# A change to a kernel

A Trainium2 kernel in raw Bass. Each change is traced through the code before it is run; then its result is given, and at the end why.

## The inputs

From the reference program:

~~~python
kernel_name = 'mk_early_fusion_embed_d1_tok_img512_r4_3cd7f2'
~~~

The reference program's inputs, by name, type and shape:

~~~text
x: float32 [8, 3, 224, 224]
x_txt: int32 [8, 512]
L0_tok_w: float32 [128, 768]
L0_tok_b: float32 [128]
L0_txt_w: float32 [50257, 128]
L0_attn_Wqkv: float32 [128, 384]
L0_attn_Wpos: float32 [128, 128]
L0_attn_u_bias: float32 [8, 16]
L0_attn_v_bias: float32 [8, 16]
L0_attn_Wproj: float32 [128, 128]
L0_attn_bproj: float32 [128]
L0_ffn_fc1_w: float32 [512, 128]
L0_ffn_fc1_b: float32 [512]
L0_ffn_fc2_w: float32 [64, 512]
L0_ffn_fc2_b: float32 [64]
~~~

## The kernel

This version passes the check below. Parts that the changes do not touch are left out, as marked.

~~~python
from contextlib import ExitStack
import concourse.bass as bass
from concourse import mybir
F32 = mybir.dt.float32
BF16 = mybir.dt.bfloat16
I32 = mybir.dt.int32
ALU = mybir.AluOpType
ACT = mybir.ActivationFunctionType
AXIS_X = mybir.AxisListType.X
BATCH = 8
CH = 128
HEADS = 8
DH = CH // HEADS
IMG = 196
TXT = 512
SEQ = IMG + TXT
TILES = 6
TP = SEQ // TILES
HALF = SEQ // 2
KP = 6
HID = 512
LOW = CH // 2
EPS = 1e-5
SCALE = DH**-0.5
GROUP = 4
ROWS = 120
STEPS = 6
SLOTS = 6
# ... lines 29 to 34 stand in the diff
    return min(ROWS, SEQ - t * ROWS)
class Tally:
    def __init__(self, sem, per, before=0):
        self.sem, self.per, self.before, self.n = sem, per, before, 0
    def start(self, it):
        self.base, self.n = it * self.per + self.before, 0
    def inc(self, instruction):
        instruction.then_inc(self.sem, 1)
# ... lines 43 to 46 left out
def alone(eng):
    eng.nop(nofuse=True)
def tiles3(ap, width):
    return ap[:, :, 0:3 * width].rearrange("p a (b c) -> p a b c", b=3)
def spread(ap, n):
    return ap.unsqueeze(2).broadcast_to([ap.shape[0], ap.shape[1], n])
def spread_to(ap, shape, axis):
    return ap.unsqueeze(axis).broadcast_to(shape)
SIDE = {"emb": 1, "emb_turn": 2, "norm_turn": 2, "proj": 4, "v": 2, "heads": 3, "back": 2, "out": 2,
        "low": 1, "fc1": 4, "fc2": 1}
# ... lines 57 to 66 stand in the diff
THIRDS_B = UNITS * THIRDS_U
LAG = 2
PV_FROM = 2
COLS = 2 * ROWS
PAIR = 2
# ... lines 72 to 77 stand in the diff
AT_OUT = (17, 18)
AT_V = (20, 21)
AT_EMB = 22
AT_EMB_TURN = (24, 25)
AT_LOW = 28
# ... lines 83 to 92 stand in the diff
def count(b, per, n):
    value = b * per + n
    return None if isinstance(value, int) and value <= 0 else value
def exists(b, n=0, per=1):
# ... lines 97 to 105 stand in the diff
        def sb(name, shape, dt=F32):
            return ctx.enter_context(nc.sbuf_tensor("s_" + name, shape, dt))
        def psum(name, shape, dt=F32):
            return ctx.enter_context(nc.psum_tensor(name, shape, dt))
# ... lines 110 to 118 stand in the diff
        shifted = [sb(f"shifted{i}", [ROWS, GROUP, SEQ]) for i in range(SHIFT_RING)]
        top = sb("top", [ROWS, GROUP])
        probs_t = [sb(f"probs_t{i}", [128, GROUP, TILES, COLS]) for i in range(2)]
# ... lines 122 to 128 stand in the diff
        fc2_t = sb("fc2_t", [128, CHUNKS, LOW])
        fc2_b = sb("fc2_b", [TP, LOW])
        w_up = sb("w_up", [LOW, HID])
        minus_half = sb("minus_half", [TP, TILES])
        early = probs_t[1][:].rearrange("p h j n -> p (h j n)")
        pe_t = early[:, 0:SEQ]
# ... lines 135 to 144 stand in the diff
        normed_t = sb("normed_t", [CH, SEQ])
        heads_all = sb("heads", [128, TILES, CH])
# ... lines 147 to 153 stand in the diff
        inv = sb("inv", [TP, 4 * GROUP])
        fin_total, fin_mean, fin_var, fin_rstd = (sb(f"fin_{x}", [TP, TILES]) for x in
                                                  ("total", "mean", "var", "rstd"))
# ... lines 157 to 163 left out
        ps_pos = psum("ps_pos", [128, 2, 512])
        ps_key = psum("ps_key", [128, 2, 512])
        ps_turn = psum("ps_turn", [128, 2, 512])
        ps_out = psum("ps_out", [128, 512])
# ... lines 168 to 183 stand in the diff
        pos_read = sem("pos_read")
        key_scored = sem("key_scored")
        summed = sem("summed")
        lowered = sem("lowered")
        turned = sem("turned")
        expd = sem("expd")
        weighed = sem("weighed")
        out_read = sem("out_read")
        filled = {job: sem(f"filled_{job}") for job in SIDE}
        emptied = {job: sem(f"emptied_{job}") for job in SIDE}
# ... lines 194 to 199 stand in the diff
        third_part = sem("third_part")
        v_spread = sem("v_spread")
        biased, fin_step, fin_centered, fin_squared, fin_var_ok, fin_rstd_ok, fin_normed = (sem(x) for x in (
            "biased", "fin_step", "fin_centered", "fin_squared", "fin_var_ok", "fin_rstd_ok", "fin_normed"))
        var_step = sem("var_step")
        low_ok, both_ok, activated, result_ok = (sem(x) for x in (
            "low_ok", "both_ok", "activated", "result_ok"))
        def reached(job, b, i=0):
            return count(b, SIDE[job], i + 1)
# ... lines 209 to 236 stand in the diff
                for half in range(2):
                    w = 2 * k + half
                    sp.wait_ge(pos_read, count(b, SLOTS_B, PAIR * (w + 1)))
                    alone(sp)
                    sp.dma_start(rows[:, PAIR * half:PAIR * (half + 1)], raw[w % RAW_RING][0:rows_of(t)]
                                 ).then_inc(raw_stored[w % RAW_RING], 16)
            def load_shifted(b, k):
                g, t = k // STEPS % UNITS, k % STEPS
                if (used := count(b, SLOTS_B, GROUP * (k - SHIFT_RING + 1))) is not None:
                    sp.wait_ge(turned, used)
                alone(sp)
                last = 2 * (k + (1 if t < STEPS - 1 else 0)) + 1
                for w in range(last - RAW_RING + 1, last + 1):
                    sp.wait_ge(raw_stored[w % RAW_RING], count(b, 16 * PAIRS_B // RAW_RING, 16 * (w // RAW_RING + 1)))
                    alone(sp)
                rows = dram["raw"][g, :, SEQ:SEQ * (SEQ + 1)].rearrange("h (n m) -> n h m", m=SEQ)
# ... lines 253 to 271 stand in the diff
                load_shifted(0, k)
            def batch(b):
                for k in range(STEPS_B):
                    if exists(b, (k + SHIFT_RING - 1) // STEPS, UNITS):
# ... lines 276 to 289 stand in the diff
            batch(BATCH - 2)
            batch(BATCH - 1)
        @block.gpsimd
        def _(pool):
            def gather(b):
                if (used := reached("emb", b - 1)) is not None:
                    pool.wait_ge(filled["emb"], used)
                alone(pool)
                pool.dma_start(patches[:], io["patches"][b]).then_inc(patches_in, 16)
                if (used := count(b, 16 * TILES, 0)) is not None:
                    pool.wait_ge(gathered, used)
# ... lines 301 to 307 stand in the diff
                    pool.indirect_dma_start(
# ... lines 309 to 326 stand in the diff
                    pool.wait_ge(weighed, used)
                alone(pool)
# ... lines 329 to 341 stand in the diff
                alone(pool)
                pool.dma_start(out[b].rearrange("(p j) c -> p j c", j=TILES), fin_h[:]
                               ).then_inc(result_stored, 16)
                pool.wait_ge(result_stored, count(b, 16, 16))
# ... lines 346 to 349 left out
            pool.memset(minus_half[:], -0.5).then_inc(presets, 1)
            gather(0)
            for i in range(RAW_RING):
# ... lines 353 to 387 stand in the diff
                if before:
                    store_result(b - 1)
            batch(0)
            with pool.Fori(1, BATCH - 2) as b:
# ... lines 392 to 398 stand in the diff
        @block.tensor
        def _(pe):
            side = {"emptied": None}
            def fill(job, b, i=0):
                if side["emptied"] is not None:
                    pe.wait_ge(*side["emptied"])
                side["emptied"] = (emptied[job], reached(job, b, i))
            def embed(b):
                fill("emb", b)
                pe.wait_ge(patches_in, count(b, 16, 16))
                for c in range(KP):
                    last = pe.matmul(ps_side[:, 0:IMG], tok_w[:, c, :], patches[:, c, :],
                                     start=(c == 0), stop=(c == KP - 1))
                last.then_inc(filled["emb"], 1)
            def turn_embedding(b, a):
                fill("emb_turn", b, a)
                pe.wait_ge(emptied["emb"], reached("emb", b))
                alone(pe)
                for i in range(3):
                    j = 3 * a + i
                    n = (IMG - j + TILES - 1) // TILES
                    last = pe.transpose(three(CH)[0:n, i, :], emb_t[:, j:IMG:TILES], ident[:])
                last.then_inc(filled["emb_turn"], 1)
            def turn_normed(b, a):
                fill("norm_turn", b, a)
                pe.wait_ge(normed_ok, count(b, 1, 1))
                for i in range(3):
                    last = pe.transpose(three(TP)[:, i, :], normed[:, 3 * a + i, :], ident[0:TP, 0:TP])
                last.then_inc(filled["norm_turn"], 1)
# ... lines 428 to 454 left out
            def project_out(b, a):
                fill("out", b, a)
                pe.wait_ge(emptied["back"], reached("back", b, 1))
                for i in range(3):
                    last = pe.matmul(three(CH)[0:TP, i, :], heads_n[:, 3 * a + i, :], w_proj[:],
                                     start=True, stop=True)
                last.then_inc(filled["out"], 1)
            def turn_low(b):
# ... lines 463 to 465 left out
                for s in range(LOWS):
                    last = pe.transpose(ps_side[0:LOW, s * TP:(s + 1) * TP], low[:, s, :], ident[0:TP, 0:TP])
# ... lines 468 to 473 left out
            def narrow(b, s):
# ... lines 475 to 477 left out
                for c in range(CHUNKS):
                    last = pe.matmul(ps_side[0:TP, s * LOW:(s + 1) * LOW], hidden[:, c, s * TP:(s + 1) * TP],
                                     fc2_t[:, c, :], start=(c == 0), stop=(c == CHUNKS - 1))
                if s == LOWS - 1:
# ... lines 482 to 506 stand in the diff
                t, hh = n // GROUP % STEPS, n % GROUP
                rows = rows_of(t)
                pe.wait_ge(lowered, count(b, SLOTS_B, n + 1))
                if (used := count(b, SLOTS_B, n)) is not None:
                    pe.wait_ge(expd, used)
                for j in range(TILES):
                    last = pe.transpose(tiles3(ps_turn, ROWS)[0:TP, j // 3, j % 3, 0:rows],
# ... lines 514 to 516 left out
            def weigh(b, m, j):
# ... lines 518 to 524 left out
                for hh in range(GROUP):
                    last = pe.matmul(ps_out[hh * VW:(hh + 1) * VW, 0:cols_], v_ones[u % UNITS][:, j, hh, :],
# ... lines 527 to 559 left out
            def batch(b):
                for n in range(SLOTS_B):
                    if exists(b, n // SLOTS_U + 1, UNITS):
                        score_positions(b, n + SLOTS_U)
# ... lines 564 to 588 stand in the diff
                if n in (1, 3):
                    turn_embedding(1, n // 2)
                if n in (20, 21):
# ... lines 592 to 615 left out
        def _(act):
            def bias_embedding(b):
                act.wait_ge(filled["emb"], reached("emb", b))
                if (used := reached("emb_turn", b - 1, 1)) is not None:
                    act.wait_ge(filled["emb_turn"], used)
                act.activation(emb_t[:], ps_side[:, 0:IMG], ACT.Identity,
# ... lines 622 to 632 stand in the diff
                    act.wait_ge(filled["proj"], used)
                if (used := count(b, 2, 0)) is not None:
                    act.wait_ge(filled["v"], used)
                act.activation(normed_t[:].rearrange("c (p a b) -> c a b p", a=2, b=3)[:, a], three(TP),
                               ACT.Copy).then_inc(emptied["norm_turn"], 1)
            def take_projection(b, i):
                act.wait_ge(filled["proj"], reached("proj", b, i))
                if i == 0:
                    act.wait_ge(filled["norm_turn"], reached("norm_turn", b, 1))
                m, a = i // 2, i % 2
# ... lines 643 to 659 stand in the diff
                    act.wait_ge(v_spread, used)
                act.activation(v_rows[:, 3 * a:3 * a + 3, :], three(CH)[0:TP], ACT.Copy
                               ).then_inc(emptied["v"], 1)
            def take_back(b, a):
                act.wait_ge(filled["back"], reached("back", b, a))
                act.activation(heads_n[:, 3 * a:3 * a + 3, :], three(TP), ACT.Copy).then_inc(emptied["back"], 1)
# ... lines 666 to 672 stand in the diff
                act.activation(low_t[:], ps_side[0:LOW, 0:LOWS * TP], ACT.Copy).then_inc(emptied["low"], 1)
            def gelu(b):
                act.wait_ge(emptied["fc1"], reached("fc1", b, 3))
                act.activation(hidden[:], hidden[:], ACT.Gelu).then_inc(activated, 1)
            def read_positions(b, n):
                w, t, hh = n // PAIR, n // GROUP % STEPS, n % PAIR
# ... lines 679 to 682 left out
                rows = rows_of(t)
                act.activation(raw[w % RAW_RING][0:rows, hh, 1:SEQ + 1].rearrange("p (a n) -> p a n", a=2),
                               ps_pos[0:rows, :, 0:HALF], ACT.Copy).then_inc(pos_read, 1)
            def exponentials(b, n):
                m, t, hh = n // THIRD, n // GROUP % STEPS, n % GROUP
                rows = rows_of(t)
# ... lines 689 to 692 left out
                at = t % 2 * ROWS
# ... lines 694 to 733 left out
            def batch(b):
                for n in range(SLOTS_B):
                    if exists(b, n // SLOTS_U + 1, UNITS):
# ... lines 737 to 765 stand in the diff
                    square(1)
                if n in (20, 21):
# ... lines 768 to 782 left out
        def _(dve):
            means = Tally(mean_step, 2)
            fin = Tally(fin_step, 8)
            def place_embedding(b, a):
                dve.wait_ge(gathered, count(b, 16 * TILES, 16 * TILES))
                dve.wait_ge(filled["emb_turn"], reached("emb_turn", b, a))
                whole = IMG // TILES
                if a == 0:
                    last = dve.tensor_copy(h[0:whole + 1, 0:3, :], three(CH)[0:whole + 1])
                else:
                    dve.tensor_copy(h[0:whole, 3:6, :], three(CH)[0:whole])
                    rest_tiles = IMG % TILES - 3
                    last = dve.tensor_copy(h[whole:whole + 1, 3:3 + rest_tiles, :],
                                           three(CH)[whole:whole + 1, 0:rest_tiles])
                last.then_inc(emptied["emb_turn"], 1)
            def means_of(b):
                means.start(b)
                dve.wait_ge(emptied["emb_turn"], reached("emb_turn", b, 1))
                m = means.inc(dve.reduce_sum(total[:], h[:], AXIS_X))
                dve.wait_ge(mean_step, m)
                means.inc(dve.tensor_scalar(mean[:], total[:], 1.0 / CH, None, ALU.mult))
# ... lines 804 to 838 stand in the diff
                dve.wait_ge(fin_step, m)
                dve.tensor_tensor(heads[:, 2 * c:2 * c + 2, :].rearrange("p j (x d) -> p (j x) d", d=DH),
                                  src[:, :, 0:DH], spread(inv[:], DH), ALU.mult).then_inc(emptied["heads"], 1)
            def add_projection(b, a):
                dve.wait_ge(biased, count(b, 1, 1))
                dve.wait_ge(filled["out"], reached("out", b, a))
                dve.tensor_tensor(fin_h[:, 3 * a:3 * a + 3, :], fin_h[:, 3 * a:3 * a + 3, :],
                                  three(CH)[0:TP], ALU.add).then_inc(emptied["out"], 1)
# ... lines 847 to 942 left out
                    result(b - 1)
            def batch(b):
# ... lines 945 to 967 stand in the diff
            batch(BATCH - 2)
            batch(BATCH - 1)
# ... lines 970 to 986 left out
    return np.stack([np.sin(ang), np.cos(ang)], axis=-1).reshape(SEQ, CH).T
def interpolation(np):
    pos = np.linspace(0.0, 1.0, CH, dtype=np.float32) * np.float32(LOW - 1)
    i0 = np.clip(np.floor(pos).astype(np.int32), 0, LOW - 2)
    w = pos - i0.astype(np.float32)
    m = np.zeros((CH, LOW), np.float32)
# ... lines 993 to 998 stand in the diff
    from concourse.bass_utils import run_bass_kernel_spmd
    x = np.asarray(inputs["x"])
# ... lines 1001 to 1005 left out
    arrays = {
        "patches": patches,
        "index": index.reshape(BATCH, TP, TILES),
        "table": np.asarray(inputs["L0_txt_w"]),
        "tok_w": np.asarray(inputs["L0_tok_w"]).T.reshape(KP, 128, CH).transpose(1, 0, 2),
# ... lines 1011 to 1018 stand in the diff
        "interp_t": interpolation(np),
        "fc1_t": np.asarray(inputs["L0_ffn_fc1_w"]).T,
# ... lines 1021 to 1026 left out
    io = {name: nc.dram_tensor(name, a.shape, mybir.dt.from_np(a.dtype), kind="ExternalInput").ap()
# ... lines 1028 to 1031 left out
~~~

## The check

Each version is built for the chip and then run in the instruction-level simulator with its race detector on. The run must end, and the outputs must be finite and agree with the reference within bounds. A version can fail by a data race, a semaphore race, a deadlock, NaN or inf, wrong values, a read of memory that it has not written, or a refusal by the build. The simulator fills memory that was never written with NaN and refuses most reads of bytes that still belong to an earlier tile. The race detector takes semaphore waits and drains, with what follows from them, as order. Queue order serves between TensorE's matmuls and transposes, except in the row-tile case below; on another engine it does not order a compute instruction's write after an earlier compute instruction's read, whatever the distance. It also counts as data races, when nothing orders them, two engines on one PSUM bank and 32-partition quadrant, reads included; two matmuls from different row tiles of one tiling mode into one bank and quadrant; and two Pool instructions in which different Q7 cores both read or both write the same 16 partitions, the cores being counted from each operand's start partition. A wait on an engine's compute instruction covers its earlier compute instructions. Most reads of SBUF or PSUM bytes last written under another tensor's name are refused, padding included.

## Change 1, to the kernel above

~~~diff
--- before.py
+++ after.py
@@ -29,6 +29,7 @@
 Q_PARTS = (0, 0, 0, 1, 1, 2)
 K_PARTS = (0, 1, 2, 0, 1, 0)
 PACKED = SLOTS * DH
+EXTRA = 3
 VW = 32
 UNITS = HEADS // GROUP
 def rows_of(t):
@@ -57,10 +58,11 @@
 HALF_TILES = TILES // 2
 CHUNKS = HID // 128
 LOWS = TILES // 2
-SPLITS = (0, 1, 2)
-SPLIT_QV, SPLIT_QU, SPLIT_K = SPLITS
+SPLITS = (0, 1)
+SPLIT_Q, SPLIT_K = SPLITS
 SLOTS_U = STEPS * GROUP
 SLOTS_B = UNITS * SLOTS_U
+HALF_Q = STEPS // 2 * ROWS
 STEPS_B = UNITS * STEPS
 THIRD = 2 * GROUP
 THIRDS_U = SLOTS_U // THIRD
@@ -72,6 +74,7 @@
 RAW_RING = 3
 PAIRS_B = SLOTS_B // PAIR
 SHIFT_RING = 3
+PRESETS = 1 + RAW_RING + 2 * UNITS
 AT_PROJ = (0, 1, 2, 3)
 AT_HEADS = (10, 11, 12)
 AT_BACK = (14, 15)
@@ -83,10 +86,10 @@
 AT_FC1 = (29, 30, 31, 32)
 AT_FC2 = (36, 37, 38)
 AT_NORM_TURN = (40, 41)
-AT_FIRST = (2, 5, 8)
-AT_REST = (3, 6, 9)
-AT_SECOND = (4, 7, 10)
-AT_LAST = (5, 8, 11)
+AT_FIRST = (2, 5)
+AT_REST = (3, 6)
+AT_SECOND = (4, 7)
+AT_LAST = (5, 8)
 AT_FIN_MEAN, AT_FIN_CENTER, AT_FIN_SQUARE, AT_FIN_VAR, AT_FIN_NORM, AT_FIN_LOW = 19, 20, 22, 23, 25, 26
 AT_GELU = 34
 AT_MEAN, AT_CENTER, AT_SQUARE, AT_VAR, AT_NORM = 27, 29, 30, 31, 34
@@ -97,9 +100,9 @@
     return not isinstance(b, int) or 0 <= b * per + n < BATCH * per
 def layer(nc, io, out):
     dram = {name: nc.dram_tensor("scratch_" + name, shape, dt, kind="Internal").ap() for name, shape, dt in (
-        ("h", (BATCH, TP, TILES * CH), F32),
-        ("qk", (BATCH, 3, 3, CH, SEQ), BF16),
+        ("qk", (BATCH, 2, 3, CH, SEQ), BF16),
         ("pos", (3, CH, SEQ), BF16),
+        ("bias", (3, HEADS, SEQ), BF16),
         ("raw", (UNITS, GROUP, SEQ * (SEQ + 1)), F32),
     )}
     with ExitStack() as ctx:
@@ -110,9 +113,8 @@
         def sem(name):
             return ctx.enter_context(nc.semaphore(name))
         ident = sb("ident", [128, 128])
-        pos_pack = sb("pos_pack", [PACKED, HEADS, SEQ], BF16)
-        qv_pack = [sb(f"qv_pack{g}", [PACKED, GROUP, SEQ], BF16) for g in range(UNITS)]
-        qu_pack = [sb(f"qu_pack{g}", [PACKED, GROUP, SEQ], BF16) for g in range(UNITS)]
+        pos_pack = sb("pos_pack", [PACKED + EXTRA, HEADS, SEQ], BF16)
+        q_pack = [sb(f"q_pack{g}", [PACKED + EXTRA, GROUP, SEQ], BF16) for g in range(UNITS)]
         k_pack = [sb(f"k_pack{g}", [PACKED, GROUP, SEQ], BF16) for g in range(UNITS)]
         v_ones = [sb(f"v_ones{g}", [TP, TILES, GROUP, VW]) for g in range(UNITS)]
         raw = [sb(f"raw{i}", [ROWS, PAIR, SEQ + 1]) for i in range(RAW_RING)]
@@ -122,7 +124,7 @@
         out_t = [sb(f"out_t{g}", [128, SEQ]) for g in range(UNITS)]
         tok_w = sb("tok_w", [128, KP, CH])
         w_qkv = sb("w_qkv", [CH, 3 * CH])
-        cols = sb("cols", [CH, 3])
+        cols = sb("cols", [CH, 2])
         w_proj = sb("w_proj", [CH, CH])
         b_proj = sb("b_proj", [TP, CH])
         fc1_b = sb("fc1_b", [128, CHUNKS])
@@ -135,10 +137,16 @@
         w_pos = early[:, 720:720 + CH]
         fc1_t = early[:, 1024:1024 + HID]
         interp_t = early[:, 1536:1536 + LOW]
+        u_heads = early[:, 1600:1600 + HEADS]
+        v_heads = early[:, 1608:1608 + HEADS]
+        v_less_u = early[:, 1616:1616 + HEADS]
+        bias_x = early[0:HEADS, 1632:1632 + SEQ]
+        bias_rest = early[0:HEADS, 2352:2352 + SEQ]
+        bias_parts = sb("bias_parts", [HEADS, 3, SEQ], BF16)
         patches = sb("patches", [128, KP, IMG])
         index = sb("index", [TP, TILES], I32)
         emb_t = sb("emb_t", [CH, IMG])
-        h = sb("h", [TP, TILES, CH])
+        h, h_next, h_now = (sb(name, [TP, TILES, CH]) for name in ("h", "h_next", "h_now"))
         total, mean, var, rstd = (sb(f"{x}", [TP, TILES]) for x in ("total", "mean", "var", "rstd"))
         normed_all = sb("normed", [128, TILES, CH])
         normed = normed_all[0:TP]
@@ -147,7 +155,10 @@
         heads = heads_all[0:TP]
         q_x = normed_all[:].rearrange("p j c -> p (j c)")[:, 0:SEQ]
         k_x = heads_all[:].rearrange("p j c -> p (j c)")[:, 0:SEQ]
-        rest = sb("rest", [CH, SEQ])
+        scratch = sb("scratch", [128, TILES, CH])
+        rest = scratch[:].rearrange("p j c -> p (j c)")[:, 0:SEQ]
+        squares = scratch[0:TP]
+        pos_rest = early[:, 3072:3072 + SEQ]
         parts = [sb(f"parts{i}", [CH, 3, SEQ], BF16) for i in range(2)]
         v_rows = sb("v_rows", [TP, TILES, CH])
         fin_h = sb("fin_h", [TP, TILES, CH])
@@ -168,16 +179,14 @@
         ps_side = psum("ps_side", [128, 512])
         def three(width):
             return ps_side[:, 0:3 * width].rearrange("p (b c) -> p b c", b=3)
-        consts_in = sem("consts_in")
+        consts_in, finish_consts_in = sem("consts_in"), sem("finish_consts_in")
         pos_in = sem("pos_in")
         presets = sem("presets")
-        patches_in, index_in, gathered, fin_h_in = (sem(x) for x in (
-            "patches_in", "index_in", "gathered", "fin_h_in"))
-        qv_in = [sem(f"qv_in{g}") for g in range(UNITS)]
-        qu_in = [sem(f"qu_in{g}") for g in range(UNITS)]
+        patches_in, index_in, gathered = (sem(x) for x in ("patches_in", "index_in", "gathered"))
+        q_in = [[sem(f"q_in{g}_{half}") for half in range(2)] for g in range(UNITS)]
         k_in = [sem(f"k_in{g}") for g in range(UNITS)]
         shifted_in = [sem(f"shifted_in{i}") for i in range(SHIFT_RING)]
-        pos_stored, h_stored, result_stored = (sem(x) for x in ("pos_stored", "h_stored", "result_stored"))
+        pos_stored, result_stored = sem("pos_stored"), sem("result_stored")
         parts_stored = [sem(f"parts_stored{i}") for i in range(2)]
         raw_stored = [sem(f"raw_stored{i}") for i in range(RAW_RING)]
         pos_scored = sem("pos_scored")
@@ -194,6 +203,9 @@
         pos_projected, up_done, up_ok = (sem(x) for x in ("pos_projected", "up_done", "up_ok"))
         mean_step, centered_ok, squared, var_ok, rstd_ok, normed_ok = (sem(x) for x in (
             "mean_step", "centered_ok", "squared", "var_ok", "rstd_ok", "normed_ok"))
+        h_kept, h_moved = sem("h_kept"), sem("h_moved")
+        bias_made, bias_step, bias_parted = sem("bias_made"), sem("bias_step"), sem("bias_parted")
+        no_bias = sem("no_bias")
         first_part = sem("first_part")
         rest_ok = sem("rest_ok")
         second_part = sem("second_part")
@@ -209,28 +221,27 @@
         block = ctx.enter_context(nc.Block())
         @block.sync
         def _(sp):
-            def load_pack(dst, src, parts_of, g, arrived):
+            def load_pack(dst, src, parts_of, g, at, arrived):
                 for s, part in enumerate(parts_of):
-                    src_heads = src[part, g * GROUP * DH:(g + 1) * GROUP * DH]
-                    sp.dma_start(dst[s * DH:(s + 1) * DH], src_heads.rearrange("(h d) n -> d h n", d=DH)
+                    src_heads = src[part, g * GROUP * DH:(g + 1) * GROUP * DH, at]
+                    sp.dma_start(dst[s * DH:(s + 1) * DH, :, at], src_heads.rearrange("(h d) n -> d h n", d=DH)
                                  ).then_inc(arrived, 16)
-            def load_qv(b, g):
-                if (used := count(b, SLOTS_B, SLOTS_U * (g - 1))) is not None:
-                    sp.wait_ge(pos_scored, used)
+            def load_q(b, g, half):
+                used_by = SLOTS_U * (g - UNITS) + SLOTS_U // 2 * (half + 1)
+                if (used := count(b, SLOTS_B, used_by)) is not None:
+                    sp.wait_ge(key_scored, used)
+                    alone(sp)
+                sp.wait_ge(parts_stored[SPLIT_Q], count(b, 16, 16))
                 alone(sp)
-                sp.wait_ge(parts_stored[0], count(b, 32, 16))
-                alone(sp)
-                load_pack(qv_pack[g], dram["qk"][b, SPLIT_QV], Q_PARTS, g, qv_in[g])
-            def load_qk(b, g):
+                at = slice(0, HALF_Q) if half == 0 else slice(HALF_Q, SEQ)
+                load_pack(q_pack[g], dram["qk"][b, SPLIT_Q], Q_PARTS, g, at, q_in[g][half])
+            def load_k(b, g):
                 if (used := count(b, SLOTS_B, SLOTS_U * (g - 1))) is not None:
                     sp.wait_ge(key_scored, used)
+                    alone(sp)
+                sp.wait_ge(parts_stored[SPLIT_K], count(b, 16, 16))
                 alone(sp)
-                sp.wait_ge(parts_stored[1], count(b, 16, 16))
-                alone(sp)
-                load_pack(qu_pack[g], dram["qk"][b, SPLIT_QU], Q_PARTS, g, qu_in[g])
-                sp.wait_ge(parts_stored[0], count(b, 32, 32))
-                alone(sp)
-                load_pack(k_pack[g], dram["qk"][b, SPLIT_K], K_PARTS, g, k_in[g])
+                load_pack(k_pack[g], dram["qk"][b, SPLIT_K], K_PARTS, g, slice(0, SEQ), k_in[g])
             def store_raw(b, k):
                 g, t = k // STEPS % UNITS, k % STEPS
                 rows = dram["raw"][g].rearrange("h (n w) -> n h w", w=SEQ + 1)[t * ROWS:t * ROWS + rows_of(t)]
@@ -253,19 +264,23 @@
                 sp.dma_start(shifted[k % SHIFT_RING][0:rows_of(t)], rows[t * ROWS:t * ROWS + rows_of(t)]
                              ).then_inc(shifted_in[k % SHIFT_RING], 16)
             for dst, src in ((pe_t, io["pe_t"]), (w_pos, io["w_pos"]), (cols[:], io["cols"]),
-                             (tok_w[:], io["tok_w"]), (ident[:], io["ident"]), (w_qkv[:], io["w_qkv"]),
-                             (fc1_t, io["fc1_t"]), (interp_t, io["interp_t"]), (w_proj[:], io["w_proj"]),
+                             (u_heads, io["u_heads"]), (v_heads, io["v_heads"]), (ident[:], io["ident"]),
+                             (tok_w[:], io["tok_w"]), (w_qkv[:], io["w_qkv"])):
+                sp.dma_start(dst, src).then_inc(consts_in, 16)
+            for dst, src in ((fc1_t, io["fc1_t"]), (interp_t, io["interp_t"]), (w_proj[:], io["w_proj"]),
                              (fc1_b[:], io["fc1_b"]), (fc2_t[:], io["fc2_t"]),
                              (b_proj[:], io["b_proj"].partition_broadcast(TP)),
                              (fc2_b[:], io["fc2_b"].partition_broadcast(TP))):
-                sp.dma_start(dst, src).then_inc(consts_in, 16)
-            load_qv(0, 0)
-            sp.wait_ge(pos_stored, 16)
+                sp.dma_start(dst, src).then_inc(finish_consts_in, 16)
+            sp.wait_ge(pos_stored, 32)
             for s, part in enumerate(K_PARTS):
                 src = dram["pos"][part].rearrange("(h d) n -> d h n", d=DH)
                 sp.dma_start(pos_pack[s * DH:(s + 1) * DH], src).then_inc(pos_in, 16)
-            load_qv(0, 1)
-            load_qk(0, 0)
+            sp.dma_start(pos_pack[PACKED:PACKED + EXTRA], dram["bias"]).then_inc(pos_in, 16)
+            for g in range(UNITS):
+                for half in range(2):
+                    load_q(0, g, half)
+            load_k(0, 0)
             for k in range(STEPS):
                 store_raw(0, k)
             for k in range(SHIFT_RING - 1):
@@ -276,14 +291,18 @@
                         load_shifted(b, k + SHIFT_RING - 1)
                     if exists(b, k // STEPS + 1, UNITS):
                         store_raw(b, k + STEPS)
-                    if k == 0:
-                        load_qk(b, 1)
-                    if k == 4 and exists(b + 1):
-                        load_qv(b + 1, 0)
+                    if k == 0 and not (isinstance(b, int) and b == 0):
+                        load_q(b, 1, 1)
+                    if k == 1:
+                        load_k(b, 1)
+                    if k == 3 and exists(b + 1):
+                        load_q(b + 1, 0, 0)
                     if k == 6 and exists(b + 1):
-                        load_qv(b + 1, 1)
+                        load_q(b + 1, 0, 1)
                     if k == 7 and exists(b + 1):
-                        load_qk(b + 1, 0)
+                        load_k(b + 1, 0)
+                    if k == 9 and exists(b + 1):
+                        load_q(b + 1, 1, 0)
             batch(0)
             with sp.Fori(1, BATCH - 2) as b:
                 batch(b)
@@ -301,7 +320,8 @@
                 alone(pool)
                 pool.dma_start(index[:], io["index"][b]).then_inc(index_in, 16)
                 if (used := count(b, 1, 0)) is not None:
-                    pool.wait_ge(normed_ok, used)
+                    pool.wait_ge(centered_ok, used)
+                    pool.wait_ge(h_kept, used)
                 pool.wait_ge(index_in, count(b, 16, 16))
                 alone(pool)
                 for j in range(TILES):
@@ -309,18 +329,26 @@
                         h[:, j, :], None, io["table"],
                         bass.IndirectOffsetOnAxis(ap=index[:, j:j + 1], axis=0),
                     ).then_inc(gathered, 16)
-            def store_h(b):
+            def keep_h(b):
                 pool.wait_ge(emptied["emb_turn"], reached("emb_turn", b, 1))
+                if (used := count(b, 1, 0)) is not None:
+                    pool.wait_ge(h_moved, used)
                 alone(pool)
-                pool.dma_start(dram["h"][b], h[:]).then_inc(h_stored, 16)
+                pool.tensor_copy(h_next[:], h[:]).then_inc(h_kept, 1)
+            def move_h(b):
+                pool.wait_ge(h_kept, count(b, 1, 1))
+                if (used := count(b, 1, 0)) is not None:
+                    pool.wait_ge(biased, used)
+                alone(pool)
+                pool.tensor_copy(h_now[:], h_next[:]).then_inc(h_moved, 1)
             def inverse_root(b, src, ready, dst, done):
                 pool.wait_ge(ready, count(b, 1, 1))
                 pool.tensor_tensor(dst[:], src[:], minus_half[:], ALU.pow).then_inc(done, 1)
             def store_parts(b, t):
-                pool.wait_ge(third_part, count(b, 3, 1 + t + 1))
+                pool.wait_ge(third_part, count(b, 2, 1 + t + 1))
                 alone(pool)
-                pool.dma_start(dram["qk"][b, t].rearrange("s c n -> c s n"), parts[t % 2][:]
-                               ).then_inc(parts_stored[t % 2], 16)
+                pool.dma_start(dram["qk"][b, t].rearrange("s c n -> c s n"), parts[t][:]
+                               ).then_inc(parts_stored[t], 16)
             def spread_v(b, g):
                 pool.wait_ge(emptied["v"], reached("v", b, 1))
                 if (used := count(b, THIRDS_B, THIRDS_U * (g - 1))) is not None:
@@ -329,13 +357,9 @@
                 pool.tensor_copy(v_ones[g][:, :, :, 0:DH],
                                  v_rows[:, :, g * GROUP * DH:(g + 1) * GROUP * DH]
                                  .rearrange("p j (h d) -> p j h d", h=GROUP)).then_inc(v_spread, 1)
-            def load_fin_h(b):
-                pool.wait_ge(h_stored, count(b, 16, 16))
-                alone(pool)
-                pool.dma_start(fin_h[:], dram["h"][b]).then_inc(fin_h_in, 16)
             def add_bias(b):
-                pool.wait_ge(fin_h_in, count(b, 16, 16))
-                pool.tensor_tensor(fin_h[:], fin_h[:], spread_to(b_proj[:], [TP, TILES, CH], 1),
+                pool.wait_ge(h_moved, count(b, 1, 1))
+                pool.tensor_tensor(fin_h[:], h_now[:], spread_to(b_proj[:], [TP, TILES, CH], 1),
                                    ALU.add).then_inc(biased, 1)
             def store_result(b):
                 pool.wait_ge(result_ok, count(b, 1, 1))
@@ -353,35 +377,35 @@
                 pool.memset(raw[i][:, :, 0:1], 0.0).then_inc(presets, 1)
             for g in range(UNITS):
                 pool.memset(v_ones[g][:], 1.0).then_inc(presets, 1)
-            pool.wait_ge(presets, 1 + RAW_RING + UNITS)
             pool.wait_ge(third_part, 1)
             pool.dma_start(dram["pos"].rearrange("s c n -> c s n"), parts[1][:]).then_inc(pos_stored, 16)
-            store_h(0)
+            keep_h(0)
+            gather(1)
             rstd_of_front(0)
-            for t in SPLITS:
-                store_parts(0, t)
-            gather(1)
+            store_parts(0, SPLIT_Q)
+            pool.wait_ge(bias_parted, 2)
+            pool.dma_start(dram["bias"].rearrange("s h n -> h s n"), bias_parts[:]).then_inc(pos_stored, 16)
+            store_parts(0, SPLIT_K)
             spread_v(0, 0)
-            store_h(1)
             rstd_of_front(1)
-            pool.wait_ge(consts_in, 16 * 13)
+            pool.wait_ge(finish_consts_in, 16 * 7)
             def batch(b):
                 before, next_, after = exists(b - 1), exists(b + 1), exists(b + 2)
                 if before:
-                    load_fin_h(b - 1)
                     add_bias(b - 1)
+                move_h(b)
                 if next_:
-                    store_parts(b + 1, SPLIT_QV)
+                    keep_h(b + 1)
+                if after:
+                    gather(b + 2)
+                if next_:
+                    store_parts(b + 1, SPLIT_Q)
                 spread_v(b, 1)
                 if next_:
-                    store_parts(b + 1, SPLIT_QU)
                     store_parts(b + 1, SPLIT_K)
-                if after:
-                    gather(b + 2)
                 if before:
                     rstd_of_finish(b - 1)
                 if after:
-                    store_h(b + 2)
                     rstd_of_front(b + 2)
                 if next_:
                     spread_v(b + 1, 0)
@@ -392,7 +416,6 @@
                 batch(b)
             batch(BATCH - 2)
             batch(BATCH - 1)
-            load_fin_h(BATCH - 1)
             add_bias(BATCH - 1)
             rstd_of_finish(BATCH - 1)
             store_result(BATCH - 1)
@@ -482,25 +505,24 @@
                     last.then_inc(filled["fc2"], 1)
             def score_positions(b, n):
                 g, t, hh = n // SLOTS_U % UNITS, n // GROUP % STEPS, n % GROUP
-                if t == 0 and hh == 0:
-                    pe.wait_ge(qv_in[g], count(b, 16 * SLOTS, 16 * SLOTS * (n // SLOTS_B + 1)))
+                if t in (0, STEPS // 2) and hh == 0:
+                    pe.wait_ge(q_in[g][t // (STEPS // 2)], count(b, 16 * SLOTS, 16 * SLOTS * (n // SLOTS_B + 1)))
                 if (used := count(b, SLOTS_B, n)) is not None:
                     pe.wait_ge(pos_read, used)
                 rows = rows_of(t)
                 for a in range(2):
-                    last = pe.matmul(ps_pos[0:rows, a, 0:HALF], qv_pack[g][:, hh, t * ROWS:t * ROWS + rows],
+                    last = pe.matmul(ps_pos[0:rows, a, 0:HALF], q_pack[g][:, hh, t * ROWS:t * ROWS + rows],
                                      pos_pack[:, g * GROUP + hh, a * HALF:(a + 1) * HALF], start=True, stop=True)
                 last.then_inc(pos_scored, 1)
             def score_keys(b, n):
                 g, t, hh = n // SLOTS_U, n // GROUP % STEPS, n % GROUP
                 if t == 0 and hh == 0:
-                    pe.wait_ge(qu_in[g], count(b, 16 * SLOTS, 16 * SLOTS))
                     pe.wait_ge(k_in[g], count(b, 16 * SLOTS, 16 * SLOTS))
                 if (used := count(b, SLOTS_B, n)) is not None:
                     pe.wait_ge(summed, used)
                 rows = rows_of(t)
                 for a in range(2):
-                    last = pe.matmul(ps_key[0:rows, a, 0:HALF], qu_pack[g][:, hh, t * ROWS:t * ROWS + rows],
+                    last = pe.matmul(ps_key[0:rows, a, 0:HALF], q_pack[g][0:PACKED, hh, t * ROWS:t * ROWS + rows],
                                      k_pack[g][:, hh, a * HALF:(a + 1) * HALF], start=True, stop=True)
                 last.then_inc(key_scored, 1)
             def turn(b, n):
@@ -564,25 +586,30 @@
                     score_keys(b, n)
                     tail(b, n)
                     side_jobs(b, n)
-            def front(b):
-                embed(b)
-                for a in range(2):
-                    turn_embedding(b, a)
-                for a in range(2):
-                    turn_normed(b, a)
-            pe.wait_ge(consts_in, 16 * 13)
+            pe.wait_ge(consts_in, 16 * 8)
             for a in range(2):
                 last = pe.matmul(ps_pos[:, a, 0:HALF], w_pos, pe_t[:, a * HALF:(a + 1) * HALF],
                                  start=True, stop=True)
             last.then_inc(pos_projected, 1)
-            pe.matmul(ps_key[0:LOW, 0, :], interp_t, fc1_t, start=True, stop=True).then_inc(up_done, 1)
-            front(0)
+            embed(0)
+            for a in range(2):
+                turn_embedding(0, a)
+            pe.wait_ge(no_bias, 1)
+            pe.wait_ge(first_part, 1)
+            for a in range(2):
+                last = pe.matmul(ps_turn[0:HEADS, a, 0:HALF], v_less_u, rest[:, a * HALF:(a + 1) * HALF],
+                                 start=True, stop=True)
+            last.then_inc(bias_made, 1)
+            for a in range(2):
+                turn_normed(0, a)
             for i in range(4):
                 project(0, i)
             for a in range(2):
                 project_v(0, a)
-            pe.wait_ge(first_part, 1)
-            pe.wait_ge(pos_in, 16 * SLOTS)
+            pe.wait_ge(finish_consts_in, 16 * 7)
+            pe.matmul(ps_key[0:LOW, 0, :], interp_t, fc1_t, start=True, stop=True).then_inc(up_done, 1)
+            pe.wait_ge(pos_in, 16 * (SLOTS + 1))
+            pe.wait_ge(presets, PRESETS)
             embed(1)
             for n in range(SLOTS_U):
                 score_positions(0, n)
@@ -622,11 +649,7 @@
                                bias=cols[:, 0:1]).then_inc(emptied["emb"], 1)
             def square(b):
                 act.wait_ge(centered_ok, count(b, 1, 1))
-                if (used := count(b, 3, 0)) is not None:
-                    act.wait_ge(rest_ok, used)
-                if (used := count(b, 1, -2)) is not None:
-                    act.wait_ge(both_ok, used)
-                act.activation(normed, h[:], ACT.Square).then_inc(squared, 1)
+                act.activation(squares, normed, ACT.Square).then_inc(squared, 1)
             def take_normed(b, a):
                 act.wait_ge(filled["norm_turn"], reached("norm_turn", b, a))
                 if (used := count(b, 4, 0)) is not None:
@@ -643,17 +666,16 @@
                 act.activation((q_x, k_x)[m][:, a * HALF:(a + 1) * HALF], ps_side[:, 0:HALF],
                                ACT.Copy).then_inc(emptied["proj"], 1)
             def first(b, t):
-                if (used := count(b, 16 * (1, 2)[t % 2 == 0], 16 * (t == 2))) is not None:
-                    act.wait_ge(parts_stored[t % 2], used)
-                if t == SPLIT_QU:
-                    act.wait_ge(pos_stored, 16)
-                act.wait_ge(emptied["proj"], reached("proj", b, 3 if t == SPLIT_K else 1))
-                bias = {SPLIT_QV: cols[:, 2:3], SPLIT_QU: cols[:, 1:2], SPLIT_K: 0.0}[t]
-                act.activation(parts[t % 2][:, 0, :], k_x if t == SPLIT_K else q_x, ACT.Identity,
-                               bias=bias).then_inc(first_part, 1)
+                if (used := count(b, 16, 0)) is not None:
+                    act.wait_ge(parts_stored[t], used)
+                if t == SPLIT_K:
+                    act.wait_ge(pos_stored, 32)
+                act.wait_ge(emptied["proj"], reached("proj", b, (1, 3)[t]))
+                act.activation(parts[t][:, 0, :], (q_x, k_x)[t], ACT.Identity, bias=(cols[:, 1:2], 0.0)[t]
+                               ).then_inc(first_part, 1)
             def second(b, t):
-                act.wait_ge(rest_ok, count(b, 3, 1 + t + 1))
-                act.activation(parts[t % 2][:, 1, :], rest[:], ACT.Copy).then_inc(second_part, 1)
+                act.wait_ge(rest_ok, count(b, 2, 1 + t + 1))
+                act.activation(parts[t][:, 1, :], rest, ACT.Copy).then_inc(second_part, 1)
             def take_v(b, a):
                 act.wait_ge(filled["v"], reached("v", b, a))
                 if (used := count(b, UNITS, 0)) is not None:
@@ -666,7 +688,7 @@
             def fin_square(b):
                 act.wait_ge(fin_centered, count(b, 1, 1))
                 if exists(b + 2):
-                    act.wait_ge(rest_ok, count(b, 3, 1 + 8))
+                    act.wait_ge(rest_ok, count(b, 2, 1 + 5))
                 act.activation(normed, heads, ACT.Square).then_inc(fin_squared, 1)
             def take_low(b):
                 act.wait_ge(filled["low"], reached("low", b))
@@ -737,29 +759,36 @@
                         read_positions(b, n + SLOTS_U)
                     tail(b, n)
                     side_jobs(b, n)
-            act.wait_ge(consts_in, 16 * 13)
+            act.wait_ge(consts_in, 16 * 8)
             act.wait_ge(pos_projected, 1)
-            pos_x = rest[:].rearrange("c (a n) -> c a n", a=2)
+            pos_x = rest.rearrange("c (a n) -> c a n", a=2)
             act.activation(parts[1][:, 0, :].rearrange("c (a n) -> c a n", a=2), ps_pos[:, :, 0:HALF],
                            ACT.Copy)
             act.activation(pos_x, ps_pos[:, :, 0:HALF], ACT.Copy).then_inc(first_part, 1)
+            bias_embedding(0)
+            act.wait_ge(rest_ok, 1)
+            act.activation(parts[1][:, 1, :], pos_rest, ACT.Copy).then_inc(second_part, 1)
+            act.wait_ge(bias_made, 1)
+            act.activation(bias_x.rearrange("c (a n) -> c a n", a=2), ps_turn[0:HEADS, :, 0:HALF], ACT.Copy)
+            act.activation(bias_parts[:, 0, :].rearrange("c (a n) -> c a n", a=2), ps_turn[0:HEADS, :, 0:HALF],
+                           ACT.Copy).then_inc(bias_parted, 1)
+            square(0)
+            for a in range(2):
+                take_normed(0, a)
+            for i in range(2):
+                take_projection(0, i)
+            first(0, SPLIT_Q)
+            for i in range(2, 4):
+                take_projection(0, i)
+            second(0, SPLIT_Q)
+            first(0, SPLIT_K)
+            second(0, SPLIT_K)
+            for a in range(2):
+                take_v(0, a)
             act.wait_ge(up_done, 1)
             act.activation(w_up[:], ps_key[0:LOW, 0, :], ACT.Copy, scale=0.5).then_inc(up_ok, 1)
-            act.wait_ge(rest_ok, 1)
-            act.activation(parts[1][:, 1, :], rest[:], ACT.Copy).then_inc(second_part, 1)
-            bias_embedding(0)
-            square(0)
-            for a in range(2):
-                take_normed(0, a)
-            for i in range(4):
-                take_projection(0, i)
-            for t in SPLITS:
-                first(0, t)
-                second(0, t)
-            for a in range(2):
-                take_v(0, a)
             bias_embedding(1)
-            act.wait_ge(presets, 1 + RAW_RING + UNITS)
+            act.wait_ge(presets, PRESETS)
             for n in range(SLOTS_U):
                 read_positions(0, n)
                 if n == 12:
@@ -804,35 +833,33 @@
                 means.close()
             def center(b):
                 dve.wait_ge(mean_step, count(b, 2, 2))
-                dve.wait_ge(h_stored, count(b, 16, 16))
-                dve.tensor_tensor(h[:], h[:], spread(mean[:], CH), ALU.subtract).then_inc(centered_ok, 1)
+                dve.tensor_tensor(normed, h[:], spread(mean[:], CH), ALU.subtract).then_inc(centered_ok, 1)
             def variance(b):
                 dve.wait_ge(squared, count(b, 1, 1))
-                dve.reduce_sum(total[:], normed, AXIS_X).then_inc(var_step, 1)
+                dve.reduce_sum(total[:], squares, AXIS_X).then_inc(var_step, 1)
                 dve.wait_ge(var_step, count(b, 1, 1))
                 dve.tensor_scalar(var[:], total[:], 1.0 / CH, EPS, ALU.mult, ALU.add).then_inc(var_ok, 1)
             def normalize(b):
                 dve.wait_ge(rstd_ok, count(b, 1, 1))
-                dve.tensor_tensor(normed, h[:], spread(rstd[:], CH), ALU.mult).then_inc(normed_ok, 1)
+                dve.tensor_tensor(normed, normed, spread(rstd[:], CH), ALU.mult).then_inc(normed_ok, 1)
             def take_rest(b, t):
-                dve.wait_ge(first_part, count(b, 3, 1 + t + 1))
-                dve.wait_ge(third_part, count(b, 3, 1 + t))
+                dve.wait_ge(first_part, count(b, 2, 1 + t + 1))
+                dve.wait_ge(third_part, count(b, 2, 1 + t))
                 if t == SPLIT_K:
-                    ins = dve.tensor_tensor(rest[:], k_x, parts[0][:, 0, :], ALU.subtract)
+                    ins = dve.tensor_tensor(rest, k_x, parts[t][:, 0, :], ALU.subtract)
                 else:
-                    bias = {SPLIT_QV: cols[:, 2:3], SPLIT_QU: cols[:, 1:2]}[t]
-                    ins = dve.scalar_tensor_tensor(out=rest[:], in0=q_x, scalar=bias, in1=parts[t % 2][:, 0, :],
+                    ins = dve.scalar_tensor_tensor(out=rest, in0=q_x, scalar=cols[:, 1:2], in1=parts[t][:, 0, :],
                                                    op0=ALU.add, op1=ALU.subtract)
                 ins.then_inc(rest_ok, 1)
             def third(b, t):
-                dve.wait_ge(second_part, count(b, 3, 1 + t + 1))
-                dve.tensor_tensor(parts[t % 2][:, 2, :], rest[:], parts[t % 2][:, 1, :],
-                                  ALU.subtract).then_inc(third_part, 1)
+                dve.wait_ge(second_part, count(b, 2, 1 + t + 1))
+                dve.tensor_tensor(parts[t][:, 2, :], rest, parts[t][:, 1, :], ALU.subtract
+                                  ).then_inc(third_part, 1)
             def divide_heads(b, c):
                 if c == 0:
                     fin.start(b)
                     if exists(b + 2):
-                        dve.wait_ge(rest_ok, count(b, 3, 1 + 9))
+                        dve.wait_ge(rest_ok, count(b, 2, 1 + 6))
                 dve.wait_ge(filled["heads"], reached("heads", b, c))
                 src = ps_side[0:TP].rearrange("p (x w) -> p x w", w=VW)
                 m = fin.inc(dve.reciprocal(inv[:], src[:, :, DH]))
@@ -945,23 +972,37 @@
                 for n in range(SLOTS_B):
                     sum_and_lower(b, n)
                     side_jobs(b, n)
-            def front(b):
-                for a in range(2):
-                    place_embedding(b, a)
-                means_of(b)
-                center(b)
-                variance(b)
-                normalize(b)
-            dve.wait_ge(consts_in, 16 * 13)
+            dve.wait_ge(consts_in, 16 * 8)
+            for g in range(UNITS):
+                dve.memset(q_pack[g][PACKED:PACKED + EXTRA], 1.0).then_inc(presets, 1)
+            dve.tensor_tensor(v_less_u, v_heads, u_heads, ALU.subtract).then_inc(no_bias, 1)
             dve.wait_ge(first_part, 1)
-            dve.tensor_tensor(rest[:], rest[:], parts[1][:, 0, :], ALU.subtract).then_inc(rest_ok, 1)
+            dve.tensor_tensor(pos_rest, rest, parts[1][:, 0, :], ALU.subtract).then_inc(rest_ok, 1)
             dve.wait_ge(second_part, 1)
-            dve.tensor_tensor(parts[1][:, 2, :], rest[:], parts[1][:, 1, :], ALU.subtract).then_inc(third_part, 1)
-            front(0)
+            dve.tensor_tensor(parts[1][:, 2, :], pos_rest, parts[1][:, 1, :], ALU.subtract).then_inc(third_part, 1)
+            for a in range(2):
+                place_embedding(0, a)
+            means_of(0)
+            center(0)
+            variance(0)
+            dve.wait_ge(bias_parted, 1)
+            b = dve.tensor_tensor(bias_rest, bias_x, bias_parts[:, 0, :], ALU.subtract)
+            b.then_inc(bias_step, 1)
+            dve.wait_ge(bias_step, 1)
+            dve.tensor_copy(bias_parts[:, 1, :], bias_rest).then_inc(bias_step, 1)
+            dve.wait_ge(bias_step, 2)
+            dve.tensor_tensor(bias_parts[:, 2, :], bias_rest, bias_parts[:, 1, :], ALU.subtract
+                              ).then_inc(bias_parted, 1)
+            normalize(0)
             for t in SPLITS:
                 take_rest(0, t)
                 third(0, t)
-            front(1)
+            for a in range(2):
+                place_embedding(1, a)
+            means_of(1)
+            center(1)
+            variance(1)
+            normalize(1)
             batch(0)
             with dve.Fori(1, BATCH - 2) as b:
                 batch(b)
@@ -993,6 +1034,11 @@
     m[np.arange(CH), i0] = np.float32(1.0) - w
     m[np.arange(CH), i0 + 1] += w
     return m
+def by_head(np, bias):
+    columns = np.zeros((CH, HEADS), np.float32)
+    for head in range(HEADS):
+        columns[head * DH:(head + 1) * DH, head] = np.asarray(bias)[head]
+    return columns
 def kernel(**inputs):
     import numpy as np
     import concourse.bacc as bacc
@@ -1011,8 +1057,10 @@
         "w_qkv": np.asarray(inputs["L0_attn_Wqkv"]),
         "w_pos": np.asarray(inputs["L0_attn_Wpos"]),
         "pe_t": position_table(np),
-        "cols": np.stack([np.asarray(inputs["L0_tok_b"]), np.asarray(inputs["L0_attn_u_bias"]).reshape(-1),
-                          np.asarray(inputs["L0_attn_v_bias"]).reshape(-1)], axis=1),
+        "cols": np.stack([np.asarray(inputs["L0_tok_b"]), np.asarray(inputs["L0_attn_u_bias"]).reshape(-1)],
+                         axis=1),
+        "u_heads": by_head(np, inputs["L0_attn_u_bias"]),
+        "v_heads": by_head(np, inputs["L0_attn_v_bias"]),
         "ident": np.eye(128, dtype=np.float32),
         "w_proj": np.asarray(inputs["L0_attn_Wproj"]),
         "b_proj": np.asarray(inputs["L0_attn_bproj"]),
~~~

### Trace

1. The diff in order.
   - Constants: EXTRA=3, two SPLITS, HALF_Q=360, PRESETS=8, shorter AT_ tuples.
   - DRAM: `h` goes, `bias` comes, `qk` has two splits.
   - SBUF: one `q_pack` of 99 partitions per unit, `pos_pack` of 99, views in `early`, `bias_parts`, `h_next`, `h_now`, `scratch` (views `rest`, `squares`).
   - Semaphores: `finish_consts_in`, `q_in[g][half]`, `h_kept`, `h_moved`, `bias_*`, `no_bias`.
   - SP: half loads, two constant groups. Pool: `keep_h`, `move_h`, no `presets` wait, gather earlier.
   - PE: new startup and a bias matmul in `ps_turn`. ACT: `square` into `squares`. DVE: `center` into `normed`, startup bias split. Host: `by_head`.

2. Space and views. Two `qu_pack` free 2·4·708·2 = 11328 bytes. Added are 6144 (`h_next`, `h_now`), 4248 (`bias_parts`) and 240 (`scratch` over `rest`), so use falls by about 700 bytes. `early` is 4·6·240 = 5760 floats. The pieces end at 708, 848, 1536, 1600, 1608, 1616, 1624, 2340, 3060 and 3780, with no overlap.

3. Constants. The first group has 8 DMAs (pe_t, w_pos, cols, u_heads, v_heads, ident, tok_w, w_qkv), and the waits are 16*8. The second has 7, waited as 16*7 by Pool before `b_proj` and by PE before `interp_t`, `fc1_t`. Later users follow PE. PRESETS = 1+3+4: minus_half, three raw, two v_ones, two q_pack memsets make 8.

4. Does removing Pool's `presets` wait leave `minus_half` and `v_ones` unordered? The Trainium skill's GPSIMD page says consecutive Pool instructions are no barrier between cores. `keep_h(0)` increments `h_kept` after the memsets, and `gather(1)` has `pool.wait_ge(h_kept, used)` with used=1, ahead of `rstd_of_front(0)` and `spread_v(0, 0)`. That wait covers the memsets.

5. Arithmetic of the bias. Rows 96..98 of `q_pack` are 1.0, memset by DVE from partition 96, a legal start. The same rows of `pos_pack` come from `dram["bias"]`, [3, 8, 708]. The bias is `v_less_u`ᵀ [128,8] against `rest` [128,354] per half, giving [8,354] in one bank each. `rest` still holds full fp32 positions, since the remainder now goes to `pos_rest`. The product is (q+u)·p + (v−u)·p, which equals (q+v)·p. `score_keys` slices `[0:PACKED]`, so the ones stay out of it. Values agree.

6. Startup cycle?
   - ACT: copies positions (first_part 1), `bias_embedding(0)`, rest_ok 1, second_part 1, bias_made, bias_parted 1, `square(0)`.
   - DVE: memsets, no_bias, rest_ok 1, third_part 1, place, center(0), variance(0), bias_parted 2, normalize(0).
   - PE: embed(0), both turns (the second needs DVE's place), bias matmul, `turn_normed`.
   - Pool: pos store, keep_h(0), gather(1) on centered_ok 1, rstd, store Q on third_part 2, bias store, store K on 3.
   `first(0, SPLIT_K)` waits pos_stored 32, reached after third_part 2, which needs only `second(0, SPLIT_Q)`, issued earlier on ACT. No circle.

7. Sharing `pos_stored` between two DMAs: the Trainium skill's DMA page warns that partial counts mix. All its waits ask for 32, the full total, so none can be met early. `pos_in` is waited at 112 for seven DMAs.

8. PSUM. ACT reads `ps_turn` before bias_parted 1; DVE waits for it before any `lowered`, and PE's `turn` waits `lowered`. `ps_key` read for `w_up` precedes ACT's `read_positions`, and PE waits pos_read 1 long before `score_keys(0,0)`. `score_positions(0,0)` on `ps_pos` follows PE's first_part wait. Each bank reuse is ordered.

9. `scratch` sharing. `square(0)` overwrites `rest`: DVE's read is behind rest_ok 1, PE's behind bias_made, both waited by ACT. Then `take_rest` overwrites `squares`: `variance` waits `var_step` on its own reduction. In a middle batch `square(b+2)` at slot 30 waits centered_ok of `center(b+2)` at slot 29, after `third(b+1, K)` at slot 8, which waited second_part. Ordered both ways.

10. `center` now writes `normed` without the rest_ok and both_ok waits that `square` had. Old readers of `q_x`: `first` on ACT is covered by first_part in `take_rest`, PE's turns by `take_projection`. DVE's own earlier reads, fin stages at 23..26 included, lie before the `means_of` at 27, and `center` waits `mean_step` of that instruction, covering them. The instruction raising `both_ok` is in left-out lines; the printed schedule gives DVE's finishing at 26 and shows no contrary reader.

11. `early` overwritten by probabilities from ACT: PE's reads sit behind bias_made and up_done, DVE's behind rest_ok 2, which ACT waits in `second(0, Q)`. Covered.

12. The h path at b=0,1,2. `keep_h(0)` needs emb_turn 2; `gather(1)` needs centered_ok 1 and h_kept 1; batch 0: `move_h(0)` h_kept 1, `keep_h(1)` h_moved 1, `gather(2)` centered_ok 2, h_kept 2. Batch 1: `add_bias(0)` h_moved 1, `move_h(1)` biased 1 and h_kept 2. In batch 7 `add_bias(6)` and `move_h(7)` run, then the tail `add_bias(7)` waits 8. `fin_h` rewriting follows the result_stored wait. All these Pool operands start at partition 0, so cores match.

13. Half loads of q. `used_by` for b+1: (0,0) 48b+12, (0,1) 48b+24, (1,0) 48b+36; (1,1) for b is 48b. Each equals the last key slot reading that half, and position reads run 24 slots earlier on PE. Can SP block? At k=3 `store_raw(9)` already needed pos slots to 39, hence PE past n=12. At k=6 raw 12 needs PE at n=27, then 24 is met. At k=9 raw 15 needs n=39, then 36 is met. Half (0,0) is loaded at k=3 before it is needed at n=24, (0,1) at k=6 before n=36, (1,1) at k=0 before n=12. PE waits 96 per batch at t 0 and 3; t=3 begins at column 360 = HALF_Q. Batch 0 loads all four at startup and skips k=0's.

14. Counts with two splits: rest_ok for `take_rest(b+2, Q)` is 1+2(b+2)+1 = 2b+6, the diff's `1 + 5`; for K it is 2b+7, `1 + 6`. `third_part` for Q of b is 2b+2, for K 2b+3, as in `store_parts`. `parts[t]` is refilled after parts_stored[t] 16b. All match.

15. Nothing followed reaches a failure. The riskiest new access is `center` writing `normed`; `dve.wait_ge(mean_step, count(b, 2, 2))` together with first_part closes it. Next is Pool's dropped preset wait, closed by h_kept in `gather(1)`. The residue is the unprinted `both_ok` producer. The forecast is a pass.

Verdict before the run: it passes the check (chance of passing: 84 in 100).

### Result

The version passed the check.

## Why change 1 passed

A near version failed with a data race:

~~~text
RaceCondition: Single-core race (core 0)
WRITE(s_h_next) without proper synchronization with prior op READ(s_h_next) which is Pool instruction #36, but this WRITE is only synchronized with Pool instructions through #30.
Prior Instruction I-1284 :  PL TensorCopy out=[dt.float32@s_h_now_set:[[768, 118], [1, 768]]] in=[dt.float32@s_h_next_set:[[768, 118], [1, 768]]]  update:S[h_moved]++1
Current Instruction I-1287 :  PL TensorCopy out=[dt.float32@s_h_next_set:[[768, 118], [1, 768]]] in=[dt.float32@s_h_set:[[768, 118], [1, 768]]]  update:S[h_kept]++1
~~~

From that version to this one:

~~~diff
--- before.py
+++ after.py
@@ -332,8 +332,12 @@
             def keep_h(b):
                 pool.wait_ge(emptied["emb_turn"], reached("emb_turn", b, 1))
+                if (used := count(b, 1, 0)) is not None:
+                    pool.wait_ge(h_moved, used)
                 alone(pool)
                 pool.tensor_copy(h_next[:], h[:]).then_inc(h_kept, 1)
             def move_h(b):
                 pool.wait_ge(h_kept, count(b, 1, 1))
+                if (used := count(b, 1, 0)) is not None:
+                    pool.wait_ge(biased, used)
                 alone(pool)
                 pool.tensor_copy(h_now[:], h_next[:]).then_inc(h_moved, 1)
~~~

The easiest place to break is the handoff of the embedded input `h` through `h_next` and `h_now`, which replaces the DRAM copy. In `batch`, `move_h(b)` reads `h_next`, then `keep_h(b + 1)` overwrites it on the same Pool queue. The line in `keep_h` that holds it is `pool.wait_ge(h_moved, used)`. For `keep_h(1)`, `used` is 1, the increment of `move_h(0)`; for `keep_h(2)` it is 2.

The near version lacks that wait. Its message names the read of `s_h_next` by I-1284, which writes `s_h_now` and updates `h_moved`, and the write by I-1287, which updates `h_kept`. The write is synchronized with Pool only through #30, while the read is #36. The deciding rule comes from the check: queue order on an engine other than TensorE does not order a compute instruction's write after an earlier compute instruction's read.

The second added wait, on `biased`, likewise puts the write of `h_now` after the read in `add_bias(b - 1)`. The message does not name that pair, so a race there is likely, not run.

Both copies start at partition 0, so each core rereads its own partitions. The Trainium skill's GPSIMD page warns only about bytes that a different core wrote, so harm on a chip from the near version is unclear.

The trace in hindsight. The forecast was right. Step 12 decided it: its values, h_moved 1 for `keep_h(1)` and biased 1 for `move_h(1)`, recount correctly. Its remark "so cores match" is true but is not the protection, since the message reports a race between such copies. Steps 4, 13 and 14 also recount: `h_kept` 1 covers the memsets, the q thresholds are 48b+12, 48b+24, 48b+36 and 48b, and `rest_ok` is 2b+6 and 2b+7. Step 10 rested on left-out lines for the `both_ok` producer, and steps 9 and 10 on unprinted side-job calls. The pass settles those doubts for the checker only. Step 15 ranked `center` above the `h_next` reuse that the near version broke.

To carry over. When a DRAM staging copy becomes a chain of Pool copies through SBUF, check each buffer's overwrite for a semaphore wait on its previous reader, even on the same Pool queue and with matching partitions.
